# A change to a kernel

A Trainium2 kernel in raw Bass. Each change is traced through the code before it is run; then its result is given, and at the end why.

## The inputs

From the reference program:

~~~python
kernel_name = 'mk_metaformer_d1_conv_nchw384_r4_fc019b'
~~~

The reference program's inputs, by name, type and shape:

~~~text
x: float32 [1, 96, 48, 48]
L0_conv_w_qkv: float32 [288, 96]
L0_conv_b_qkv: float32 [288]
L0_conv_w_dw: float32 [288, 1, 3, 3]
L0_conv_b_dw: float32 [288]
L0_conv_w_proj: float32 [96, 96]
L0_conv_b_proj: float32 [96]
L0_conv_temperature: float32 [8, 1, 1]
L0_conv_a1: float32 [1]
L0_conv_a2: float32 [1]
L0_conv_a3: float32 [1]
L0_conv_a4: float32 [1]
L0_ffn_gate_w: float32 [96, 4]
L0_ffn_gate_b: float32 [4]
L0_ffn_w1: float32 [4, 96, 384]
L0_ffn_b1: float32 [4, 384]
L0_ffn_w2: float32 [4, 384, 96]
L0_ffn_b2: float32 [4, 96]
~~~

## The kernel

This version passes the check below. Parts that the changes do not touch are left out, as marked.

~~~python
import concourse.bass as bass
from concourse import mybir
from contextlib import ExitStack
F32 = mybir.dt.float32
F32R = mybir.dt.float32r
BF16 = mybir.dt.bfloat16
I32 = mybir.dt.int32
ALU = mybir.AluOpType
ACT = mybir.ActivationFunctionType
AX = mybir.AxisListType
C = 96
IMG = 48
TOK = IMG * IMG
POOL = IMG // 2
PIX = POOL * POOL
PAD = POOL + 2
HEADS = 8
DH = C // HEADS
KEEP = (DH // 2, DH * 2 // 3, DH * 3 // 4, DH * 4 // 5)
E = 4
HID = 4 * C
HT = HID // 128
NH = E * HT
CH = 384
NCH = TOK // CH
TPC = CH // 128
NT = TOK // 128
# ... lines 28 to 40 stand in the diff
TURNS_IN_FIRST = ((), (), (), (1,), (2,), (3, 4))
# ... lines 42 to 48 stand in the diff
HB = 3
BANK = 512
TB = PIX // C
HP = PIX // 2
P_QKV = 0
P_PROJ = P_QKV + 3 * C
# ... lines 55 to 61 left out
P_A = P_TEMP + 1
P_B2 = P_A + 4
P_END = P_B2 + E
# ... lines 65 to 67 left out
K_CEN = K_TRI + DH * DH
K_END = K_CEN + XW
# ... lines 70 to 78 left out
def finished(q):
    return tuple(e for e in range(E) if (HT * e + HT - 1) // 2 == q)
# ... lines 81 to 93 left out
    return not is_chunk(c, 0) and p in HIGH_BY_SCALAR
def pairs_until(c, p):
    return (divmod(n, NPAIR) for n in range(c * NPAIR + p + 1))
# ... lines 97 to 107 left out
def is_chunk(c, n):
    return isinstance(c, int) and c == n
def build(nc, x, xt, par, b1, w1, w2, const, gbias, gates, out):
    ctx = ExitStack()
    with ctx:
        def sb(name, shape, dt=F32):
            return ctx.enter_context(nc.sbuf_tensor(name, shape, dt))
        def sem(name):
            return ctx.enter_context(nc.semaphore(name))
        psum = ctx.enter_context(nc.psum_tensor("psum", [128, 8 * BANK], F32))
        def bank(b, rows=C, cols=BANK, at=0):
            return psum[0:rows, b * BANK + at:b * BANK + at + cols]
        xs = sb("xs", [C, TOK])
        pars = sb("pars", [C + 1, P_END])
# ... lines 122 to 126 left out
        w1_hi = sb("w1_hi", [C + 1, E * HID], F32R)
        w1_lo = sb("w1_lo", [C + 1, E * HID], F32R)
        w2s = sb("w2s", [128, NH * C])
# ... lines 130 to 135 left out
        khat = sb("khat", [C, PIX])
# ... lines 137 to 140 left out
        xn_hi = sb("xn_hi", [C + 1, TOK], F32R)
        xn_lo = sb("xn_lo", [C + 1, TOK], F32R)
        var = sb("var", [128, NT])
# ... lines 144 to 149 left out
        qkc = sb("qkc", [C, 2 * PIX])
        qkT = sb("qkT", [C, 2 * PIX])
        vc = sb("vc", [C, PIX])
# ... lines 153 to 159 left out
        sqj = sb("sqj", [C, PIX])
        qpart = sb("qpart", [C, PIX])
        ssq = sb("ssq", [C, 4])
        n2 = sb("n2", [C, 2])
# ... lines 164 to 166 left out
        rnorm = sb("rnorm", [C, 2])
# ... lines 168 to 181 left out
        attT = sb("attT", [C, C])
# ... lines 183 to 192 left out
        gb = sb("gb", [C, E * CH])
        hf = sb("hf", [128, 2 * 2 * CH])
        h_hi = sb("h_hi", [128, HB * 2 * CH], F32R)
        h_whole = sb("h_whole", [128, HB * 2 * CH])
        h_lo = sb("h_lo", [128, HB * 2 * CH], F32R)
        y0 = sb("y0", [C, KEPT * CH])
        yg = sb("yg", [C, E * CH])
        x_in = sem("x_in")
        xt_in = [sem(f"xt_in{i}") for i in range(3)]
        gbias_in = sem("gbias_in")
        par_in, ident_in, cst_in, w1_in, w2_in = sem("par_in"), sem("ident_in"), sem("cst_in"), sem("w1_in"), sem("w2_in")
        ones_set = sem("ones_set")
        idle_set = sem("idle_set")
        dw_split = sem("dw_split")
        kp_split = sem("kp_split")
        lastrow_set, go_set = sem("lastrow_set"), sem("go_set")
        diag_set, qd_set = sem("diag_set"), sem("qd_set")
        qp_split = sem("qp_split")
        w_split = sem("w_split")
        w_high = sem("w_high")
        dve_chain = sem("dve_chain")
        ln = [{n: sem(f"ln{i}_{n}") for n in
               ("stats", "rstd", "by_vector", "by_scalar", "turned", "hi", "lo")} for i in range(2)]
        xn_copied = sem("xn_copied")
        x2_prefilled, x2T_done, raw_taken = sem("x2_prefilled"), sem("x2T_done"), sem("raw_taken")
        wx_mm, wx_set = sem("wx_mm"), sem("wx_set")
        qkv_done, pool_done = sem("qkv_done"), sem("pool_done")
        kconv_done, k_ready = sem("kconv_done"), sem("k_ready")
        qmm_done, qconv_done = sem("qmm_done"), sem("qconv_done")
        vtap_done, v_ready, qtap_done = sem("vtap_done"), sem("v_ready"), sem("qtap_done")
        ssq_done, knorm_done, khat_ready = sem("ssq_done"), sem("knorm_done"), sem("khat_ready")
        qkT_done, qkT_copied = sem("qkT_done"), sem("qkT_copied")
        score_done = sem("score_done")
        nmax_done, exp_done = sem("nmax_done"), sem("exp_done")
        att_ready, attT_done, attT_copied = sem("att_ready"), sem("attT_done"), sem("attT_copied")
        av_done, gelu_o, proj_done, proj_ready = sem("av_done"), sem("gelu_o"), sem("proj_done"), sem("proj_ready")
        x2_ready = sem("x2_ready")
        gsub_done, gexp_done, gate_done = sem("gsub_done"), sem("gexp_done"), sem("gate_done")
        gT_done, gT_copied = sem("gT_done"), sem("gT_copied")
        l1_done, gelu_done, h_split, l2_done = sem("l1_done"), sem("gelu_done"), sem("h_split"), sem("l2_done")
        hi_copied = sem("hi_copied")
# ... lines 234 to 239 stand in the diff
        def padded(g):
            return pooled[:, g * PAD * PAD:(g + 1) * PAD * PAD].rearrange("p (a b) -> p a b", b=PAD)
        def tap(g, t, r0=0, rows=POOL):
            dy, dx = divmod(t, 3)
            return padded(g)[:, r0 + dy:r0 + dy + rows, dx:dx + POOL]
        def by_tile(t):
            return t[:, :].rearrange("p (t e) -> p t e", e=E)
        def per_expert(t):
            return t[:, :].unsqueeze(2).broadcast_to([128, NT, E])
# ... lines 249 to 254 left out
        def x2_tile(k, n=C, at=0):
            b, t = (7, k) if k < TPC else (4 + (k - TPC) // XP, (k - TPC) % XP)
            return bank(b, 128, n, at=t * XW + at)
        def bank_tiles(b):
            return range(TPC) if b == 7 else range(TPC + (b - 4) * XP, TPC + (b - 3) * XP)
        def wait_normalised(engine, tiles):
            for order, which in ((BY_VECTOR_2, "by_vector"), (BY_SCALAR_2, "by_scalar")):
                last = max((order.index(k) + 1 for k in tiles if k in order), default=0)
                if last:
                    engine.wait_ge(ln[1][which], last)
        def tap_of(t, ap, b):
            dy, dx = divmod(t, 3)
            r = b * POOL // 2 + dy
            return ap[:, :].rearrange("p (a b) -> p a b", b=PAD)[:, r:r + POOL // 2, dx:dx + POOL]
        def x2_views(ap, c):
            px = CH // 4
            xv = cols(xs, c).rearrange("p (n f) -> p n f", f=4)
# ... lines 272 to 277 stand in the diff
        def _(sp):
            for i in range(3):
                sp.dma_start(xT[:, xt_part(i)], xt[:, xt_part(i)]).then_inc(xt_in[i], 16)
            sp.wait_ge(xt_in[2], 16)
            sp.dma_start(w1s[0:C, :].rearrange("p (e h) -> p e h", e=E),
                         w1.rearrange("e d h -> d e h")).then_inc(w1_in, 16)
            sp.dma_start(w1s[C:C + 1, :], b1).then_inc(w1_in, 16)
            sp.dma_start(w2s[:, :].rearrange("p (j d) -> p j d", d=C),
                         w2.rearrange("e (t p) d -> p (e t) d", p=128)).then_inc(w2_in, 16)
            sp.dma_start(xs[:, :], x).then_inc(x_in, 16)
            sp.dma_start(gbs[:, :], gbias).then_inc(gbias_in, 16)
            sp.wait_ge(gT_copied, 1)
            sp.dma_start(gates.rearrange("e (t p) -> t e p", p=128), gateT[:, :]).then_inc(gates_out, 16)
            sp.wait_ge(gates_out, 16)
            for c in range(NCH + 1):
                if c < NCH:
                    for e in range(E):
# ... lines 295 to 304 stand in the diff
                return pool.tensor_tensor(dst, src, hi.bitcast(F32), ALU.subtract).then_inc(done, 1)
            pool.memset(pooled[:, :], 0.0).then_inc(ones_set, 1)
            pool.wait_ge(ones_set, 1)
            pool.memset(go[C:C + 1, :], 1.0).then_inc(go_set, 1)
            pool.wait_ge(go_set, 1)
            pool.wait_ge(par_in, 32)
            pool.wait_ge(dw_split, 1)
            low(dw_lo[:, :], pars[0:C, P_DW:P_DW + 27], dw_hi[:, :], dw_split)
            pool.wait_ge(dw_split, 2)
            pool.wait_ge(ident_in, 16)
            def low_diagonal(t):
                pool.tensor_scalar(diag_lo[:, t * C:(t + 1) * C], ident[0:C, 0:C],
                                   dw_lo[:, 9 + t:10 + t].bitcast(F32), None, ALU.mult).then_inc(diag_set, 1)
            for t in range(9):
                low_diagonal(t)
            for t in range(Q_TAPS, 9):
                pool.tensor_scalar(qd_lo[:, t * C:(t + 1) * C], ident[0:C, 0:C],
                                   dw_lo[:, t:t + 1].bitcast(F32), None, ALU.mult).then_inc(qd_set, 1)
            pool.wait_ge(ln[0]["by_vector"], NT - 3 * len(BY_SCALAR))
# ... lines 324 to 332 left out
            pool.wait_ge(x2_prefilled, 1)
            pool.wait_ge(proj_ready, 2)
            pool.wait_ge(raw_taken, 2)
            for c in range(NCH):
# ... lines 337 to 339 left out
                pool.tensor_tensor(xv, xv, pv, ALU.add).then_inc(x2_ready, 1)
            pool.wait_ge(x2_ready, NCH)
            for c in range(NCH):
                for e in range(E if c < NCH - 1 else E - 1):
                    pool.wait_ge(y_gated, c * E + e + 1)
                    if e:
                        pool.wait_ge(acc_done, c * E + e)
                    pool.tensor_tensor(cols(xs, c), cols(xs, c), cols(yg, e), ALU.add).then_inc(acc_done, 1)
        @block.scalar
        def _(act):
            act.dma_start(pars[0:C, :], par[0:C, :]).then_inc(par_in, 16)
            act.dma_start(pars[C:C + 1, :], par[C:C + 1, :]).then_inc(par_in, 16)
# ... lines 352 to 354 left out
            act.activation(dw_hi[:, :], pars[0:C, P_DW:P_DW + 27], ACT.Copy).then_inc(dw_split, 1)
            act.wait_ge(go_set, 1)
            act.activation(xn_lo[C:C + 1, :], go[C:C + 1, :], ACT.Copy, scale=0.0).then_inc(lastrow_set, 1)
            act.wait_ge(ident_in, 16)
            for t in range(9):
                w = P_DW + 9 + t
                act.activation(diag_hi[:, t * C:(t + 1) * C], ident[0:C, 0:C], ACT.Copy,
                               scale=pars[0:C, w:w + 1]).then_inc(diag_set, 1)
            act.wait_ge(wx_mm, 1)
            act.activation(cst[0:C, K_CEN + C:K_END], bank(6, cols=E), ACT.Copy).then_inc(wx_set, 1)
            def normalise(c):
                act.wait_ge(ln[0]["rstd"], 1 if c * TPC < FIRST else 2)
                for k in range(c * TPC, (c + 1) * TPC):
                    act.activation(xnT[:, k * C:(k + 1) * C], xT[:, k * C:(k + 1) * C], ACT.Identity,
                                   scale=seed[:, k:k + 1], bias=nmr[:, k:k + 1]).then_inc(ln[0]["by_scalar"], 1)
            def normalise_x2(k):
                act.activation(xnT[:, k * C:(k + 1) * C], x2_tile(k), ACT.Copy,
                               scale=seed[:, k:k + 1]).then_inc(ln[1]["by_scalar"], 1)
            def copy_turned(c):
                act.wait_ge(ln[0]["turned"], c + 1)
                act.activation(cols(go, c)[0:C], bank(turn_bank(0, c), cols=CH), ACT.Copy).then_inc(xn_copied, 1)
            def take_high(c):
                act.wait_ge(ln[1]["turned"], c + 1)
                act.activation(cols(xn_hi, c)[0:C], bank(turn_bank(1, c), cols=CH), ACT.Copy).then_inc(ln[1]["hi"], 1)
# ... lines 379 to 382 left out
            act.activation(wx[:, :], bank(7, C + 1, XW), ACT.Copy).then_inc(wx_set, 1)
            act.wait_ge(w1_in, 32)
            act.activation(w1_hi[:, :], w1s[:, :], ACT.Copy).then_inc(w_high, 1)
# ... lines 386 to 390 left out
            act.activation(w2_hi[:, :], w2s[:, :], ACT.Copy).then_inc(w_high, 1)
# ... lines 392 to 394 left out
            act.activation(kp_hi[:, :], pooled[:, PAD * PAD:2 * PAD * PAD], ACT.Copy).then_inc(kp_split, 1)
            act.wait_ge(pool_done, Q_POOLED)
            act.activation(qp_hi[:, :], pooled[:, 0:PAD * PAD], ACT.Copy).then_inc(qp_split, 1)
            for t in range(Q_TAPS, 9):
                w = P_DW + t
                act.activation(qd_hi[:, t * C:(t + 1) * C], ident[0:C, 0:C], ACT.Copy,
                               scale=pars[0:C, w:w + 1]).then_inc(qd_set, 1)
            for b in range(2):
                half = slice(PIX + b * HP, PIX + (b + 1) * HP)
                act.wait_ge(kconv_done, b + 1)
# ... lines 405 to 427 stand in the diff
                act.activation(pr[:, b * HP:(b + 1) * HP], bank(1 + 2 * b, cols=HP), ACT.Identity,
                               bias=pars[0:C, P_BPROJ:P_BPROJ + 1]).then_inc(proj_ready, 1)
            take_high(0)
            projection(0)
            projection(1)
            def gelu(c, p):
                act.wait_ge(l1_done, c * NPAIR + p + 1)
                src = psum[:, (p % 2) * 2 * BANK:(p % 2 + 1) * 2 * BANK].rearrange(
                    "p (j n) -> p j n", n=BANK)[:, :, 0:CH]
                if is_whole(c, p):
                    if not (is_chunk(c, 0) and p < HB):
                        act.wait_ge(l2_done, 2 * (c * NPAIR + p - HB + 1))
                    act.activation(cols(h_whole, p % HB, 2 * CH).rearrange("p (j n) -> p j n", n=CH), src,
                                   ACT.Gelu).then_inc(gelu_done, 1)
# ... lines 442 to 444 left out
                if high_by_scalar(c, p):
                    act.wait_ge(l2_done, 2 * (c * NPAIR + p - HB + 1))
                    act.activation(cols(h_hi, p % HB, 2 * CH).rearrange("p (j n) -> p j n", n=CH), src, ACT.Gelu)
                act.activation(cols(hf, p % 2, 2 * CH).rearrange("p (j n) -> p j n", n=CH), src,
                               ACT.Gelu).then_inc(gelu_done, 1)
            def take_gates():
                act.wait_ge(gT_done, 1)
                act.activation(gateT[:, :], bank(5, NT * E, 128), ACT.Copy).then_inc(gT_copied, 1)
            def keep_outputs(c, q):
                for e in finished(q):
                    if c * E + e < KEPT:
                        act.wait_ge(l2_done, c * NH + (e + 1) * HT)
                        act.activation(cols(y0, c * E + e), bank(7 - e % 2, cols=CH), ACT.Identity,
                                       bias=pars[0:C, P_B2 + e:P_B2 + e + 1]).then_inc(y0_done, 1)
            def chunk(c):
                for p in range(NPAIR):
                    gelu(c, p)
                    if is_chunk(c, 0):
# ... lines 463 to 468 left out
                        if p == 3:
                            act.wait_ge(gsub_done, 1)
                            act.activation(ge[:, :], gs[:, :], ACT.Tanh, scale=0.5).then_inc(gexp_done, 1)
                        if p >= LAG:
                            keep_outputs(c, p - LAG)
                    if is_chunk(c, 1):
# ... lines 475 to 478 left out
                        if p < LAG:
                            keep_outputs(0, p - LAG + NPAIR)
            chunk(0)
            chunk(1)
            with act.Fori(2, NCH - 1) as c:
                chunk(c)
            chunk(NCH - 1)
        @block.vector
        def _(dve):
            chain = [0]
            def link(ins, beside=None, step=0):
                chain[0] += 1
                ins.then_inc(dve_chain, 1)
                if beside:
                    beside(step)
# ... lines 494 to 510 stand in the diff
                                  cols(xn_hi, c)[0:C].bitcast(F32), ALU.subtract).then_inc(ln[1]["lo"], 1)
            def split(c, p):
                n = c * NPAIR + p
                dve.wait_ge(gelu_done, n + 1)
                dve.wait_ge(l2_done, 2 * (n - HB + 1))
                h = cols(hf, p % 2, 2 * CH)
                hi, lo = cols(h_hi, p % HB, 2 * CH), cols(h_lo, p % HB, 2 * CH)
# ... lines 518 to 520 left out
                dve.tensor_tensor(lo, h, hi.bitcast(F32), ALU.subtract).then_inc(h_split, 1)
            def second_norm():
                moments = mv[:, :].rearrange("p (t k) -> p t k", k=2)
                done = ln[1]["stats"]
                def statistics(k):
                    dve.wait_ge(x2T_done, k + 1 if k == TPC - 1 else (k + XP - TPC) // XP * XP + TPC)
                    dve.bn_stats(stats[:, k * 6:(k + 1) * 6], x2_tile(k)).then_inc(done, 1)
                def normalise(k):
                    dve.tensor_scalar(xnT[:, k * C:(k + 1) * C], x2_tile(k), seed[:, k:k + 1], None,
                                      ALU.mult).then_inc(ln[1]["by_vector"], 1)
                def scale(z, beside):
                    for k in range(z.start, z.stop):
# ... lines 533 to 539 stand in the diff
                        statistics(TPC + step - 2)
                for k in range(TPC):
                    statistics(k)
                link(scale(slice(0, TPC), beside_first))
                for k in range(TPC):
                    normalise(k)
                dve.tensor_tensor(by_tile(gs)[:, 0:TPC], bank(7, 128, TPC * XW).rearrange(
# ... lines 547 to 554 stand in the diff
                dve.wait_ge(ln[1]["rstd"], 1)
                raw = psum[:, 4 * BANK:7 * BANK].rearrange("p (b n) -> p b n", n=BANK)[:, :, 0:XP * XW].rearrange(
                    "p b (t n) -> p b t n", n=XW)[:, :, :, C:XW]
                rstd = seed[:, TPC:].rearrange("p (b t) -> p b t", t=XP).unsqueeze(3).broadcast_to([128, 3, XP, E])
                dve.tensor_tensor(gs[:, TPC * E:].rearrange("p (b t e) -> p b t e", t=XP, e=E), raw, rstd,
                                  ALU.mult).then_inc(raw_taken, 1)
                for k in BY_VECTOR_2[TPC:]:
                    normalise(k)
            def first_norm():
                moments = mv[:, :].rearrange("p (t k) -> p t k", k=2)
                done = ln[0]["stats"]
# ... lines 566 to 568 left out
                    dve.bn_stats(stats[:, k * 6:(k + 1) * 6], xT[:, k * C:(k + 1) * C]).then_inc(done, 1)
                def normalise(k):
                    dve.tensor_scalar(xnT[:, k * C:(k + 1) * C], xT[:, k * C:(k + 1) * C], mv[:, 2 * k:2 * k + 1],
                                      seed[:, k:k + 1], ALU.subtract, ALU.mult).then_inc(ln[0]["by_vector"], 1)
                def scale(z, beside):
                    for k in range(z.start, z.stop):
# ... lines 575 to 595 stand in the diff
                    for k in range(c * TPC, (c + 1) * TPC):
                        normalise(k)
            def pool(g, h):
                dve.wait_ge(qkv_done, 1 + QKV_ORDER.index((g, 2 * h + 1)))
                b = PAIR_BANK[g, h]
                src = psum[0:C, b * BANK:(b + 2) * BANK].rearrange("p (c n) -> p c n", n=BANK)[:, :, 0:CH].rearrange(
# ... lines 602 to 605 left out
            dve.memset(xn_hi[C:C + 1, :].bitcast(F32), 1.0).then_inc(lastrow_set, 1)
# ... lines 607 to 611 left out
            def whole_tap(g, t, first, o, done):
                w = pars[0:C, P_DW + 9 * g + t:P_DW + 9 * g + t + 1]
                if first:
                    return dve.tensor_scalar(grid(o), tap(g, t), w, pars[0:C, P_BDW + g:P_BDW + g + 1], ALU.mult,
                                             ALU.add)
                dve.wait_ge(done, t)
                return dve.scalar_tensor_tensor(grid(o), tap(g, t), w, grid(o), ALU.mult, ALU.add)
            def v_tap(t):
                whole_tap(2, t, t == 0, vc[:, :], vtap_done).then_inc(vtap_done if t < 8 else v_ready, 1)
            for t in range(KNORM_AT):
                if t < Q_TAPS:
                    whole_tap(0, t, t == 0, qpart[:, :], qtap_done).then_inc(qtap_done, 1)
                v_tap(t)
            def v_beside(step):
# ... lines 626 to 632 stand in the diff
                dve.wait_ge(qmm_done, b + 1)
                q = qkc[:, b * HP:(b + 1) * HP]
# ... lines 635 to 644 stand in the diff
            link(dve.scalar_tensor_tensor(sc_blk[:, :], bank(0, cols=C), rqt[:, 0:1], cst[0:C, K_BLK:K_BLK + C],
                                          ALU.mult, ALU.mult))
            link(dve.tensor_reduce(sc[:, :], sc_blk[:, :].rearrange("p (h d) -> p d h", d=DH), AX.X, ALU.add))
            dve.tensor_reduce(nmax[:, :], sc[:, :], AX.X, ALU.max, negate=True).then_inc(nmax_done, 1)
            other = sc[:, :].unsqueeze(1).broadcast_to([C, DH, DH])
            own = sc[:, :].unsqueeze(2).broadcast_to([C, DH, DH])
            sq3 = lambda t: t[:, :].rearrange("p (i j) -> p i j", j=DH)
            link(dve.tensor_tensor(sq3(ahead), other, own, ALU.subtract))
            link(dve.tensor_tensor(above[:, :], ahead[:, :], cst[0:C, K_TRI:K_TRI + DH * DH], ALU.is_gt))
            link(dve.tensor_reduce(rank[:, :], sq3(above), AX.X, ALU.add))
            dve.wait_ge(exp_done, 1)
            for i, k in enumerate(KEEP):
                ins = dve.scalar_tensor_tensor(kept[:, i * DH:(i + 1) * DH], rank[:, :], float(k), ex[:, :],
                                               ALU.is_lt, ALU.mult, accum_out=ksum[:, i:i + 1])
            link(ins)
            link(dve.reciprocal(coef[:, :], ksum[:, :]))
            link(dve.tensor_tensor(coef[:, :], coef[:, :], pars[0:C, P_A:P_A + 4], ALU.mult))
# ... lines 662 to 665 left out
            dve.tensor_tensor(att_blk[:, :].rearrange("p (h d) -> p h d", d=DH),
                              att[:, :].unsqueeze(1).broadcast_to([C, HEADS, DH]),
                              cst[0:C, K_BLK:K_BLK + C].rearrange("p (h d) -> p h d", d=DH),
                              ALU.mult).then_inc(att_ready, 1)
            dve.wait_ge(attT_done, 1)
            dve.tensor_copy(attT[:, :], bank(1, cols=C)).then_inc(attT_copied, 1)
# ... lines 672 to 678 left out
            def compare_experts():
# ... lines 680 to 688 left out
                dve.tensor_reduce(grank[:, :], g4, AX.X, ALU.add).then_inc(gcompared, 1)
            def weigh_experts():
# ... lines 691 to 701 left out
                dve.tensor_tensor(by_tile(gate), by_tile(gate), per_expert(gsum), ALU.mult).then_inc(gate_done, 1)
            def output(c, e):
                dve.wait_ge(gb_in[e], 16 * c + 16)
                if not is_chunk(c, 0):
                    dve.wait_ge(acc_done, (c - 1) * E + e + 1)
                if is_kept(c, e):
                    dve.wait_ge(y0_done, c * E + e + 1)
                    dve.tensor_tensor(cols(yg, e), cols(y0, c * E + e), cols(gb, e), ALU.mult).then_inc(y_gated, 1)
                else:
                    dve.wait_ge(l2_done, c * NH + (e + 1) * HT)
                    dve.scalar_tensor_tensor(cols(yg, e), bank(7 - e % 2, cols=CH),
                                             pars[0:C, P_B2 + e:P_B2 + e + 1], cols(gb, e),
                                             ALU.add, ALU.mult).then_inc(y_gated, 1)
            def chunk(c):
                for p in range(NPAIR):
                    if is_chunk(c, 1) and p == TURN_GATES_AT + 2:
# ... lines 718 to 720 left out
                    for d, e in gated_now(c, p):
                        output(d, e)
# ... lines 723 to 726 left out
            low_from_bank(2)
            weigh_experts()
            low_from_bank(3)
            low_from_bank(4)
            split(0, NPAIR - 1)
            chunk(1)
# ... lines 733 to 744 stand in the diff
                for _ in range(n):
                    pe.matmul(bank(b, 128), idle_b[:, 0:128], idle_b[:, :], start=True, stop=True)
            def turn_back(i, c):
                if i == 0:
                    if c >= 2:
                        pe.wait_ge(xn_copied, c - 1)
                else:
                    wait_normalised(pe, range(c * TPC, (c + 1) * TPC))
                    if c in (1, 2):
                        wait_normalised(pe, bank_tiles(turn_bank(1, c)))
                    elif c >= 3:
                        pe.wait_ge(ln[1]["lo"], c - 1)
                which = "by_scalar" if c in BY_SCALAR else "by_vector"
                ahead = sum((d in BY_SCALAR) == (c in BY_SCALAR) for d in range(c)) * TPC
                for t in range(TPC):
                    k = c * TPC + t
                    if i == 0:
                        pe.wait_ge(ln[0][which], ahead + t + 1)
                    ins = pe.transpose(bank(turn_bank(i, c), cols=128, at=t * 128), xnT[:, k * C:(k + 1) * C], ident)
                ins.then_inc(ln[i]["turned"], 1)
# ... lines 765 to 791 left out
            def conv(at, taps, w_hi, w_lo, p_hi, p_lo, split, done):
                for b in range(2):
# ... lines 794 to 799 left out
                    for t in taps:
                        ins = pe.matmul(bank(at + b, cols=HP), w_hi[:, t * C:(t + 1) * C], tap_of(t, p_lo, b),
                                        start=False, stop=(t == 8))
                    ins.then_inc(done, 1)
            pe.wait_ge(xn_copied, NCH)
# ... lines 805 to 811 left out
            def turn(g, b):
                for t in range(TB // 2):
                    at = b * HP + t * C
                    src = khat[:, at:at + C] if g else qkc[:, at:at + C]
                    ins = pe.transpose(bank(2 + 4 * g + b, cols=C, at=t * C), src, ident[0:C, 0:C])
                ins.then_inc(qkT_done, 1)
            def prefill(tiles):
                for k in tiles:
                    ins = pe.matmul(x2_tile(k, XW), xs[:, k * 128:(k + 1) * 128], cst[0:C, K_CEN:K_END],
                                    start=k in (0, TPC, TPC + XP, TPC + 2 * XP), stop=False, skip_group_check=True)
                return ins
# ... lines 823 to 849 stand in the diff
                pe.wait_ge(gelu_o, n + 1)
                for k in range(t0, t1):
                    pe.matmul(x2_tile(k, XW), go[:, k * 128:(k + 1) * 128], wx[:, :], start=False, stop=True,
                              skip_group_check=True).then_inc(x2T_done, 1)
            def projection(b):
                pe.matmul(bank(1 + 2 * b, cols=HP), pars[0:C, P_PROJ:P_PROJ + C],
# ... lines 856 to 873 stand in the diff
                    ins = three(bank(2 * (p % 2) + j % 2, 128, CH), w1_hi[:, w], w1_lo[:, w], cols(xn_hi, c),
                                cols(xn_lo, c))
                ins.then_inc(l1_done, 1)
            def output_bank_free(c, e):
                if is_chunk(c, 0) and e < 2:
                    wait_normalised(pe, bank_tiles(7 - e))
                    pe.wait_ge(raw_taken, 1)
                    return
                if is_kept(c, e - 2):
                    pe.wait_ge(y0_done, c * E + e - 1)
                else:
                    pe.wait_ge(y_gated, c * E + e - 1)
            def second_product(c, q):
                if is_whole(c, q):
                    pe.wait_ge(gelu_done, c * NPAIR + q + 1)
                else:
                    pe.wait_ge(h_split, splits(c, q))
                for j in (2 * q, 2 * q + 1):
                    e, t = divmod(j, HT)
                    if t == 0:
                        output_bank_free(c, e)
                    o = bank(7 - e % 2, cols=CH)
                    w = slice(j * C, (j + 1) * C)
                    at = (q % HB) * 2 * CH + (j % 2) * CH
                    if is_whole(c, q):
                        ins = pe.matmul(o, w2s[:, w], h_whole[:, at:at + CH], start=(t == 0), stop=(t == HT - 1))
                    else:
                        ins = three(o, w2_hi[:, w], w2_lo[:, w], h_hi[:, at:at + CH], h_lo[:, at:at + CH],
                                    start=(t == 0), stop=(t == HT - 1))
                    ins.then_inc(l2_done, 1)
            def chunk(c):
                for p in range(NPAIR):
                    if not (is_chunk(c, 0) and p < 2):
                        pe.wait_ge(gelu_done, c * NPAIR + p - 1)
                    if p == 0 and isinstance(c, int) and c:
                        pe.wait_ge(ln[1]["hi"], c + 1)
# ... lines 910 to 916 stand in the diff
                    if is_chunk(c, 1) and p == TURN_GATES_AT:
                        turn_gates()
                    if is_chunk(c, 1) and p == TURN_GATES_AT + 1:
                        turn_back(1, 5)
                    if p >= LAG:
                        second_product(c, p - LAG)
                    elif not is_chunk(c, 0):
                        second_product(c - 1, p - LAG + NPAIR)
            chunk(0)
            chunk(1)
            pe.wait_ge(ln[1]["lo"], NCH)
# ... lines 928 to 935 stand in the diff
    k[:, K_ID:K_ID + 128] = np.eye(128)
    k[:C, K_BLK:K_BLK + C] = np.kron(np.eye(HEADS), np.ones((DH, DH)))
    k[:C, K_CEN:K_CEN + C] = np.eye(C) - 1.0 / C
    k[:, K_TRI:K_TRI + DH * DH] = -np.finfo(np.float32).tiny * np.tril(np.ones((DH, DH)), -1).reshape(-1)
    return k
def kernel(x, L0_conv_w_qkv, L0_conv_b_qkv, L0_conv_w_dw, L0_conv_b_dw, L0_conv_w_proj, L0_conv_b_proj,
# ... lines 942 to 948 left out
    xp = f(f(x).reshape(C, POOL, 2, POOL, 2).transpose(0, 1, 3, 2, 4)).reshape(C, TOK)
# ... lines 950 to 980 left out
~~~

## The check

Each version is built for the chip and then run in the instruction-level simulator with its race detector on. The run must end, and the outputs must be finite and agree with the reference within bounds. A version can fail by a data race, a semaphore race, a deadlock, NaN or inf, wrong values, a read of memory that it has not written, or a refusal by the build. The simulator fills memory that was never written with NaN and refuses most reads of bytes that still belong to an earlier tile.

## Change 1, to the kernel above

~~~diff
--- before.py
+++ after.py
@@ -28,13 +28,16 @@
 HALF = NCH // 2
 NPAIR = NH // 2
 LAG = 2
-IDLE = {"start": 27, "softmax": 2, "turned": 1}
+R_A, R_B, R_D = 1.19462228, 0.8408186804293909, 0.3181392240115599
+R_UNIT = 8.297690914887248
+R_SQ = 1.0 / R_UNIT ** 2
+IDLE = {"start": 27, "softmax": 2}
 BY_SCALAR = (1, 3, 5)
 FIRST = 6
 XT_PARTS = (0, 3, 9, 18)
 XP = 5
 XW = C + E
-GO_PARTS = ((0, 0, 3), (0, 3, 9), (1, 9, 18))
+GO_PARTS = ((0, 0, 3), (2, 3, 9), (3, 9, 18))
 BY_VECTOR_2 = (0, 1, 2, 3, 4, 5, 6, 7, 13, 14, 15, 16, 17)
 BY_SCALAR_2 = (8, 9, 10, 11, 12)
 SCALAR_TILES = {1: (8, 9), 2: (10, 11, 12)}
@@ -42,7 +45,8 @@
 WHOLE = {0: (0, 1, 2, 3, 4), 1: (), NCH - 1: (4, 5)}
 EARLY_WHOLE = len(WHOLE[0]) + len(WHOLE[1])
 HIGH_BY_SCALAR = (0, 1, 2, 3, 4, 5)
-PREFILL = ((3, 4, 5), (6, 7, 8), (9, 10, 11, 12, 0, 1, 2, 13, 14, 15, 16, 17))
+TURN_ORDER = ((0, 0), (1, 0), (1, 1), (0, 1))
+PREFILL = ((3, 4, 5, 6, 7), (8, 9, 10, 11, 12, 0, 1, 2, 13, 14, 15, 16, 17))
 KEPT = 4
 TURN_GATES_AT = 0
 SECOND_CHUNK = {1: ((0, 0), (0, 1)), 2: ((0, 2), (0, 3)), 3: ((1, 0),), 4: ((1, 1),)}
@@ -234,6 +238,7 @@
         gates_out, gb_in = sem("gates_out"), [sem(f"gb_in{e}") for e in range(E)]
         y_gated, acc_done = sem("y_gated"), sem("acc_done")
         y0_done = sem("y0_done")
+        last_l2, last_gated, last_sum = sem("last_l2"), sem("last_gated"), sem("last_sum")
         gcompared = sem("gcompared")
         out_done = sem("out_done")
         block = ctx.enter_context(nc.Block())
@@ -272,6 +277,8 @@
             return xv, cols(ap, c, px).unsqueeze(2).broadcast_to([C, px, 4])
         def xt_part(i):
             return slice(XT_PARTS[i] * C, XT_PARTS[i + 1] * C)
+        def last_half(b):
+            return slice(TOK - CH + b * CH // 2, TOK - CH + (b + 1) * CH // 2)
         def cols(ap, c, n=CH):
             return ap[:, bass.ds(c * n, n)]
         @block.sync
@@ -295,10 +302,13 @@
                         if c:
                             sp.wait_ge(y_gated, (c - 1) * E + e + 1)
                         sp.dma_start(cols(gb, e), gates[e, c * CH:(c + 1) * CH].partition_broadcast(C)).then_inc(gb_in[e], 16)
-                if c:
+                if 0 < c < NCH:
                     sp.wait_ge(acc_done, c * E)
                     sp.dma_start(out[:, (c - 1) * CH:c * CH], cols(xs, c - 1)).then_inc(out_done, 16)
-            sp.wait_ge(out_done, 16 * NCH)
+            for b in range(2):
+                sp.wait_ge(last_sum, b + 1)
+                sp.dma_start(out[:, last_half(b)], xs[:, last_half(b)]).then_inc(out_done, 16)
+            sp.wait_ge(out_done, 16 * (NCH + 1))
         @block.gpsimd
         def _(pool):
             def low(dst, src, hi, done):
@@ -405,23 +415,23 @@
                 act.activation(qkc[:, half], bank(4 + b, cols=HP), ACT.Identity,
                                bias=pars[0:C, P_BDW + 1:P_BDW + 2]).then_inc(k_ready, 1)
                 act.wait_ge(k_ready, b + 1)
-                act.activation(sqj[:, b * HP:(b + 1) * HP], qkc[:, half], ACT.Square,
+                act.activation(sqj[:, b * HP:(b + 1) * HP], qkc[:, half], ACT.Square, scale=1.0 / R_UNIT,
                                accum_out=ssq[:, 1 + 2 * b:2 + 2 * b]).then_inc(ssq_done, 1)
             act.wait_ge(knorm_done, 1)
-            act.activation(khat[:, :], qkc[:, PIX:], ACT.Copy, scale=rnorm[:, 1:2]).then_inc(khat_ready, 1)
-            for g in (1, 0):
-                for b in range(2):
-                    act.wait_ge(qkT_done, 2 * (1 - g) + b + 1)
+            for b in range(2):
+                act.activation(khat[:, b * HP:(b + 1) * HP], qkc[:, PIX + b * HP:PIX + (b + 1) * HP], ACT.Copy,
+                               scale=rnorm[:, 1:2]).then_inc(khat_ready, 1)
+            for i, (g, b) in enumerate(TURN_ORDER):
+                    act.wait_ge(qkT_done, i + 1)
                     act.activation(qkT[:, g * PIX + b * HP:g * PIX + (b + 1) * HP],
                                    bank(2 + 4 * g + b, cols=HP), ACT.Copy).then_inc(qkT_copied, 1)
             act.wait_ge(nmax_done, 1)
             act.activation(ex[:, :], sc[:, :], ACT.Exp, bias=nmax[:, 0:1]).then_inc(exp_done, 1)
-            for b, t0, t1 in GO_PARTS:
-                act.wait_ge(av_done, b + 1)
-                first = t0 * 32 - b * HP
+            for n, (b, t0, t1) in enumerate(GO_PARTS):
+                act.wait_ge(av_done, n + 1)
                 px = (t1 - t0) * 32
                 act.activation(go[0:C, t0 * 128:t1 * 128].rearrange("p (n f) -> p n f", f=4),
-                               bank(2 + b, cols=px, at=first).unsqueeze(2).broadcast_to([C, px, 4]),
+                               bank(b, cols=px).unsqueeze(2).broadcast_to([C, px, 4]),
                                ACT.Gelu).then_inc(gelu_o, 1)
             def projection(b):
                 act.wait_ge(proj_done, b + 1)
@@ -494,17 +504,15 @@
                 dve.wait_ge(dve_chain, chain[0])
             def rsqrt(y, v, nh, t, u, beside=None):
                 dve.tensor_scalar(nh, v, -0.5, None, ALU.mult)
-                link(dve.tensor_scalar(y.bitcast(I32), v.bitcast(I32), -0.5, 1597463007.0, ALU.mult, ALU.add),
+                link(dve.tensor_scalar(y.bitcast(I32), v.bitcast(I32), -0.5, 1595932665.0, ALU.mult, ALU.add),
                      beside, 1)
                 link(dve.tensor_tensor(t, y, y, ALU.mult), beside, 2)
                 link(dve.tensor_tensor(t, t, nh, ALU.mult), beside, 3)
-                dve.scalar_tensor_tensor(y, t, 1.5, y, ALU.add, ALU.mult)
-                link(dve.scalar_tensor_tensor(u, t, 1.5, t, ALU.add, ALU.mult), beside, 4)
-                link(dve.scalar_tensor_tensor(t, t, 1.5, u, ALU.add, ALU.mult), beside, 5)
-                link(dve.scalar_tensor_tensor(y, t, 1.5, y, ALU.add, ALU.mult), beside, 6)
-                link(dve.tensor_tensor(t, y, y, ALU.mult), beside, 7)
-                link(dve.tensor_tensor(t, t, nh, ALU.mult), beside, 8)
-                return dve.scalar_tensor_tensor(y, t, 1.5, y, ALU.add, ALU.mult)
+                dve.scalar_tensor_tensor(y, t, R_A, y, ALU.add, ALU.mult)
+                link(dve.scalar_tensor_tensor(u, t, R_A, t, ALU.add, ALU.mult), beside, 4)
+                link(dve.scalar_tensor_tensor(t, t, R_A, u, ALU.add, ALU.mult), beside, 5)
+                link(dve.scalar_tensor_tensor(u, t, R_B, t, ALU.add, ALU.mult), beside, 6)
+                return dve.scalar_tensor_tensor(y, u, R_D, y, ALU.add, ALU.mult)
             def low_from_bank(c):
                 dve.wait_ge(ln[1]["hi"], c + 1)
                 dve.tensor_tensor(cols(xn_lo, c)[0:C], bank(turn_bank(1, c), cols=CH),
@@ -533,7 +541,7 @@
                         dve.wait_ge(done, k + 1)
                         ins = dve.bn_aggr(mv[:, 2 * k:2 * k + 2], stats[:, k * 6:(k + 1) * 6])
                     link(ins, beside, 0)
-                    link(dve.tensor_scalar(var[:, z], moments[:, z, 1], 1e-5, None, ALU.add))
+                    link(dve.tensor_scalar(var[:, z], moments[:, z, 1], 1e-5, R_SQ, ALU.add, ALU.mult))
                     return rsqrt(seed[:, z], var[:, z], nhalf[:, z], newton[:, z], newton2[:, z], beside)
                 def beside_first(step):
                     if step >= 2:
@@ -547,8 +555,8 @@
                     "p (t n) -> p t n", n=XW)[:, :, C:XW],
                                   seed[:, 0:TPC].unsqueeze(2).broadcast_to([128, TPC, E]),
                                   ALU.mult).then_inc(raw_taken, 1)
-                for k in range(TPC + 7, NT):
-                    if k == NT - 2:
+                for k in range(TPC + 5, NT):
+                    if k == NT - 4:
                         low_from_bank(0)
                     statistics(k)
                 scale(slice(TPC, NT), None).then_inc(ln[1]["rstd"], 1)
@@ -575,21 +583,21 @@
                         dve.wait_ge(done, k + 1)
                         ins = dve.bn_aggr(mv[:, 2 * k:2 * k + 2], stats[:, k * 6:(k + 1) * 6])
                     link(ins, beside, 0)
-                    link(dve.tensor_scalar(var[:, z], moments[:, z, 1], 1e-6, None, ALU.add))
+                    link(dve.tensor_scalar(var[:, z], moments[:, z, 1], 1e-6, R_SQ, ALU.add, ALU.mult))
                     link(rsqrt(seed[:, z], var[:, z], nhalf[:, z], newton[:, z], newton2[:, z], beside))
                     dve.scalar_tensor_tensor(nmr[:, z], moments[:, z, 0], -1.0, seed[:, z], ALU.mult,
                                              ALU.mult).then_inc(ln[0]["rstd"], 1)
                 def beside_first(step):
                     statistics(FIRST + step)
                 def beside_second(step):
-                    if step == 6:
+                    if step == 4:
                         pool(1, 0)
                 for k in range(FIRST):
                     statistics(k)
                 scale(slice(0, FIRST), beside_first)
                 for k in range(TPC):
                     normalise(k)
-                for k in range(FIRST + 9, NT):
+                for k in range(FIRST + 7, NT):
                     statistics(k)
                 scale(slice(FIRST, NT), beside_second)
                 for c in (2, 4):
@@ -626,7 +634,7 @@
                 if KNORM_AT + step < 9:
                     v_tap(KNORM_AT + step)
             dve.wait_ge(ssq_done, 2)
-            link(dve.tensor_scalar(n2[:, 1:2], ssq[:, 1:2], ssq[:, 3:4], 1e-24, ALU.add, ALU.max), v_beside, 0)
+            link(dve.tensor_scalar(n2[:, 1:2], ssq[:, 1:2], ssq[:, 3:4], 1e-24 * R_SQ, ALU.add, ALU.max), v_beside, 0)
             rsqrt(rnorm[:, 1:2], n2[:, 1:2], n2h[:, 1:2], n2t[:, 1:2], n2u[:, 1:2], v_beside).then_inc(knorm_done, 1)
             dve.wait_ge(qtap_done, Q_TAPS)
             for b in range(2):
@@ -635,10 +643,10 @@
                 dve.tensor_tensor(q, bank(b, cols=HP), qpart[:, b * HP:(b + 1) * HP],
                                   ALU.add).then_inc(qconv_done, 1)
                 dve.wait_ge(qconv_done, b + 1)
-                ins = dve.scalar_tensor_tensor(sqj[:, b * HP:(b + 1) * HP], q, 1.0, q, ALU.mult, ALU.mult,
+                ins = dve.scalar_tensor_tensor(sqj[:, b * HP:(b + 1) * HP], q, R_SQ, q, ALU.mult, ALU.mult,
                                                accum_out=ssq[:, 2 * b:2 * b + 1])
             link(ins)
-            link(dve.tensor_scalar(n2[:, 0:1], ssq[:, 0:1], ssq[:, 2:3], 1e-24, ALU.add, ALU.max))
+            link(dve.tensor_scalar(n2[:, 0:1], ssq[:, 0:1], ssq[:, 2:3], 1e-24 * R_SQ, ALU.add, ALU.max))
             link(rsqrt(rnorm[:, 0:1], n2[:, 0:1], n2h[:, 0:1], n2t[:, 0:1], n2u[:, 0:1]))
             link(dve.tensor_tensor(rqt[:, :], rnorm[:, 0:1], pars[0:C, P_TEMP:P_TEMP + 1], ALU.mult))
             dve.wait_ge(score_done, 1)
@@ -733,12 +741,18 @@
             with dve.Fori(2, NCH - 1) as c:
                 chunk(c)
             chunk(NCH - 1)
-            for q in range(NPAIR - LAG, NPAIR):
-                for e in finished(q):
-                    output(NCH - 1, e)
-            dve.wait_ge(y_gated, NCH * E)
-            dve.wait_ge(acc_done, NCH * E - 1)
-            dve.tensor_tensor(cols(xs, NCH - 1), cols(xs, NCH - 1), cols(yg, E - 1), ALU.add).then_inc(acc_done, 1)
+            output(NCH - 1, E - 2)
+            dve.wait_ge(gb_in[E - 1], 16 * NCH)
+            for b in range(2):
+                y = cols(yg, E - 1)[:, b * CH // 2:(b + 1) * CH // 2]
+                dve.wait_ge(last_l2, b + 1)
+                dve.scalar_tensor_tensor(y, bank(6 - 2 * b, cols=CH // 2), pars[0:C, P_B2 + E - 1:P_B2 + E],
+                                         cols(gb, E - 1)[:, b * CH // 2:(b + 1) * CH // 2],
+                                         ALU.add, ALU.mult).then_inc(last_gated, 1)
+                if b == 0:
+                    dve.wait_ge(acc_done, NCH * E - 1)
+                dve.wait_ge(last_gated, b + 1)
+                dve.tensor_tensor(xs[:, last_half(b)], xs[:, last_half(b)], y, ALU.add).then_inc(last_sum, 1)
         @block.tensor
         def _(pe):
             def idle(n, b):
@@ -823,27 +837,23 @@
             pe.wait_ge(x_in, 16)
             pe.wait_ge(wx_set, 2)
             pe.wait_ge(k_ready, 2)
+            for g, b in TURN_ORDER:
+                pe.wait_ge(khat_ready if g else qconv_done, b + 1)
+                turn(g, b)
             prefill(PREFILL[0])
-            pe.wait_ge(khat_ready, 1)
-            for b in range(2):
-                turn(1, b)
-            for b in range(2):
-                pe.wait_ge(qconv_done, b + 1)
-                turn(0, b)
-            prefill(PREFILL[1])
             pe.wait_ge(qkT_copied, 4)
             for j in range(TB):
                 ins = pe.matmul(bank(0, cols=C), qkT[:, j * C:(j + 1) * C], qkT[:, PIX + j * C:PIX + (j + 1) * C],
                                 start=(j == 0), stop=(j == TB - 1))
             ins.then_inc(score_done, 1)
-            prefill(PREFILL[2]).then_inc(x2_prefilled, 1)
+            prefill(PREFILL[1]).then_inc(x2_prefilled, 1)
             idle(IDLE["softmax"], 3)
             pe.wait_ge(att_ready, 1)
             pe.transpose(bank(1, cols=C), att_blk[:, :], ident[0:C, 0:C]).then_inc(attT_done, 1)
             pe.wait_ge(attT_copied, 1)
             pe.wait_ge(v_ready, 1)
-            for b in range(2):
-                pe.matmul(bank(2 + b, cols=HP), attT[:, :], vc[:, b * HP:(b + 1) * HP],
+            for b, t0, t1 in GO_PARTS:
+                pe.matmul(bank(b, cols=(t1 - t0) * 32), attT[:, :], vc[:, t0 * 32:t1 * 32],
                           start=True, stop=True).then_inc(av_done, 1)
             pe.wait_ge(go_set, 1)
             for n, (b, t0, t1) in enumerate(GO_PARTS):
@@ -856,18 +866,30 @@
                           go[0:C, b * 4 * HP:(b + 1) * 4 * HP].rearrange("p (n f) -> p n f", f=4)[:, :, 0],
                           start=True, stop=True).then_inc(proj_done, 1)
             projection(0)
+            projection(1)
             turn_back(1, 0)
-            projection(1)
             def turn_gates():
                 pe.wait_ge(gate_done, 1)
                 pe.wait_ge(ln[1]["lo"], 5)
                 pe.transpose(bank(5, NT * E, 128), gate[:, :], ident).then_inc(gT_done, 1)
-            idle(IDLE["turned"], 0)
             pe.wait_ge(lastrow_set, 2)
-            pe.wait_ge(proj_ready, 1)
+            pe.wait_ge(w_split, 2)
             pe.wait_ge(ln[1]["hi"], 1)
-            pe.wait_ge(ln[1]["lo"], 1)
-            pe.wait_ge(w_split, 2)
+            def opening_products():
+                for high in (True, False):
+                    if not high:
+                        pe.wait_ge(ln[1]["lo"], 1)
+                    for j in range(2):
+                        w = slice(j * 128, (j + 1) * 128)
+                        o = bank(j, 128, CH)
+                        if high:
+                            if j == 1:
+                                pe.wait_ge(proj_ready, 1)
+                            pe.matmul(o, w1_hi[:, w], cols(xn_hi, 0), start=True, stop=False)
+                            pe.matmul(o, w1_lo[:, w], cols(xn_hi, 0), start=False, stop=False)
+                        else:
+                            ins = pe.matmul(o, w1_hi[:, w], cols(xn_lo, 0), start=False, stop=True)
+                ins.then_inc(l1_done, 1)
             def first_product(c, p):
                 for j in (2 * p, 2 * p + 1):
                     w = slice(j * 128, (j + 1) * 128)
@@ -910,7 +932,10 @@
                         pe.wait_ge(ln[1]["lo"], c + 1)
                     if is_chunk(c, 0) and p == 1:
                         pe.wait_ge(proj_ready, 2)
-                    first_product(c, p)
+                    if is_chunk(c, 0) and p == 0:
+                        opening_products()
+                    else:
+                        first_product(c, p)
                     if is_chunk(c, 0):
                         for d in TURNS_IN_FIRST[p]:
                             turn_back(1, d)
@@ -928,8 +953,24 @@
             with pe.Fori(2, NCH - 1) as c:
                 chunk(c)
             chunk(NCH - 1)
-            for q in range(NPAIR - LAG, NPAIR):
-                second_product(NCH - 1, q)
+            def last_product(j, b, at):
+                return pe.matmul(bank(6 - 2 * b, cols=CH // 2), w2s[:, j * C:(j + 1) * C],
+                                 h_whole[:, at + b * CH // 2:at + (b + 1) * CH // 2],
+                                 start=(j == NH - HT), stop=(j == NH - 1))
+            q = NPAIR - LAG
+            at = (q % HB) * 2 * CH
+            pe.wait_ge(gelu_done, NCH * NPAIR - 1)
+            j = 2 * q
+            pe.matmul(bank(7, cols=CH), w2s[:, j * C:(j + 1) * C], h_whole[:, at:at + CH],
+                      start=False, stop=True).then_inc(l2_done, 1)
+            output_bank_free(NCH - 1, E - 1)
+            for b in range(2):
+                last_product(j + 1, b, at + CH)
+            at = ((q + 1) % HB) * 2 * CH
+            pe.wait_ge(gelu_done, NCH * NPAIR)
+            for b in range(2):
+                last_product(j + 2, b, at)
+                last_product(j + 3, b, at + CH).then_inc(last_l2, 1)
 def _constants():
     import numpy as np
     k = np.zeros((128, K_END), np.float32)
~~~

### Trace

1. The diff, hunk by hunk.
 - Constants: R_A, R_B, R_D, R_UNIT and R_SQ are new. IDLE loses "turned". GO_PARTS uses banks 0, 2, 3. TURN_ORDER is new and PREFILL becomes two groups.
 - Three semaphores are new: last_l2, last_gated, last_sum. `last_half` is new.
 - SP: the last output chunk goes out as two half DMAs on last_sum.
 - ACT: Square is scaled, khat is written in halves, the qkT copies are reordered, and Gelu reads one bank per part.
 - DVE: rsqrt is shorter, with scaled variances and norms. `beside` steps now end at 6, and the statistics loops start earlier.
 - DVE tail: output(5,3) becomes two halves from banks 6 and 4.
 - PE: turns, prefill, av split, projection order, opening_products, and a tail with split products.

2. rsqrt algebra. Does the result carry 1/sqrt(v) when v' = v·R_SQ? R_SQ is about 0.014524. The magic number drops by 1530342, or 0.182 of an exponent. A typical t = -0.5·v'·y² is then about -0.388. y1 = y(0.806), and t2 = -0.388·0.65 = -0.252. u = t2(t2+0.8408) = -0.1485, and u+R_D = 0.1697. y1·sqrt(v') = 0.710, and the product is 0.1205 = 1/8.2977. The slope at t2 is 2t+R_B = 0.336, against an ideal 0.336; the second derivative is 2 against 2.0. The final step is of third order and the scale is right.

3. Are the inputs scaled alike? `1e-5, R_SQ, ALU.add, ALU.mult` gives (var+eps)·R_SQ. Square with `scale=1.0 / R_UNIT` gives k²·R_SQ. The query uses `q, R_SQ, q`, and the floors carry R_SQ. All agree. Hazards in rsqrt: y is written unlinked, then two linked ops and a third pass before the final read. u is rewritten only after its reader was linked. This closes.

4. Steps beside rsqrt: 0 to 6, seven in all. The first norm covers statistics 6..12, then the loop starts at FIRST+7 = 13. The second norm covers steps 2..6, tiles 3..7, then starts at 8. pool(1,0) sits at step 4, which exists. v_tap needs KNORM_AT ≥ 2 to reach tap 8; KNORM_AT is in left-out lines, so nothing is concluded from it.

5. Turns. The order (0,0), (1,0), (1,1), (0,1) writes banks 2, 6, 7, 3. Waits are qconv_done 1, khat_ready 1, khat_ready 2, qconv_done 2. turn(1,0) reads khat[0:288], written by the first half copy. ACT copies with qkT_done 1..4 in the same order. DVE reaches qconv_done without needing qkT, so no cycle forms. Prefill[0], tiles 3..7, is bank 4, and k_ready 2 was waited. Prefill[1] starts banks 5, 7, 6 at tiles 8, 0, 13 after qkT_copied 4. Each bank's first tile carries start.

6. av parts: vc columns 0:96, 96:288, 288:576 into banks 0, 2, 3. Bank 0's score was read before att_ready. Banks 2 and 3 were copied by qkT_copied 4. ACT waits av_done 1, 2, 3, for three increments. Projections use banks 1 and 3 after gelu_o 3 and attT_copied. No overlap.

7. Opening products write banks 0 and 1. Bank 0 was read by the first Gelu, covered by gelu_o. Bank 1 waits proj_ready 1. `ln[1]["lo"]` ≥ 1 precedes the xn_lo reads and the p=1 products. Could the order lock? DVE's low_from_bank(0) needs hi 1, ACT needs turned 1, and PE needs tiles 0..2, normalised earlier on DVE. After take_high(0), ACT drains both projections. It closes.

8. PE tail. NH=12, HT=3, NPAIR=6, q=4: j=8 closes e=2 in bank 7, and l2_done reaches 5·12+9 = 69, what output(5,2) waits. j=9,10,11 go to bank 6 (columns 0:192) and bank 4 (columns 192:384). h_whole offsets: q=4 gives 768 and 1152, q=5 gives 1536 and 1920, equal to the old formula. gelu_done 35 and 36 match. `output_bank_free(5, 3)` waits y_gated 22, the reader of bank 6. Bank 4's early readers precede `pe.wait_ge(ln[1]["lo"], NCH)`. last_l2 is incremented by b=0, then b=1, in MATMUL order. Sound.

9. Counts: y_gated now ends at 23. SP's greatest wait on it is 20, and Pool's is 23. acc_done ends at 23; SP's loop stops at 20. out_done ends at 16·7 = 112, matching `16 * (NCH + 1)`. No hang.

10. What went with output(5,3)? The old call had `dve.wait_ge(acc_done, (c - 1) * E + e + 1)` = 4·4+3+1 = 20. It holds the write of yg slot 3 until Pool has finished reading the chunk-4 value there. The new tail waits `gb_in[E - 1]` ≥ 96 and `last_l2` ≥ 1, then writes the first half of `cols(yg, E - 1)`. The `acc_done` ≥ 23 wait stands after that write.

11. Does another path imply acc_done 20?
 - output(5,2) waits acc_done (4·4)+2+1 = 19, Pool's add (4,2), one short.
 - gb_in[3] = 96: SP issues that load after y_gated 20, before its own acc_done 20 wait at c=5.
 - last_l2: PE's chain is gelu_done, l2_done and y_gated 22. y_gated 22 comes from output(5,1), which waits acc_done 18. ACT waits nothing from Pool's adds in the printed lines.
 - y_gated 20 orders Pool's read after the old write of slot 3, in the opposite direction.
 So Pool's `tensor_tensor(cols(xs, 4), ..., cols(yg, 3), ALU.add)` and DVE's write to yg[:, 1152:1344] are unordered. The Trainium overview page states that engines run independently and synchronise only through semaphores.

12. Is the second half guarded? For b=1 the acc_done 23 wait has passed. The sums on xs follow acc_done 23, and each half follows last_gated b+1. Only the first half is exposed.

13. Weighing: arithmetic, banks, counts and the new tail products hold. The lost acc_done 20 wait leaves a write after read on yg between DVE and Pool. Pool would normally have finished in time, so values would likely be right, but a detector that works by ordering should report it. The left-out DVE chunk lines could hold another wait, which is a small reservation. The forecast is a data race on yg.

Verdict before the run: it fails with a data race (chance of passing: 14 in 100).

### Result

The version failed with a data race.

~~~text
RaceCondition: Single-core race (core 0)
WRITE(yg) without proper synchronization with prior op READ(yg) which is Pool instruction #53, but this WRITE is only synchronized with Pool instructions through #52.
Prior Instruction I-224 :  PL TensorTensor wait:S[acc_done]>=19 out=[dt.float32@xs_set+1536:[[2304, 96], [1, 384]]] in=[dt.float32@xs_set+1536:[[2304, 96], [1, 384]], dt.float32@yg_set+1152:[[1536, 96], [1, 384]]] op=AluOpType.add  update:S[acc_done]++1
Current Instruction I-1084 : DVE TensorScalarPtr wait:S[last_l2]>=1 out=[dt.float32@yg_set+1152:[[1536, 96], [1, 192]]] in=[dt.float32@psum_set+3072:[[4096, 96], [1, 192]], dt.float32@pars_set+523:[[524, 96], [1, 1]], dt.float32@gb_set+1152:[[1536, 96], [1, 192]]] op0=AluOpType.add reverse0=False op1=AluOpType.mult reverse1=False apply_transpose=False is_tensor_scalar_addr=False is_scalar_tensor_tensor=True is_tensor_tensor_scan=False negate_second_output=False  update:S[last_gated]++1
~~~

## Trying a fix

Steps 10 and 11 found this fault. Pool #53 is the add waiting `acc_done` ≥ 19; #52 is what `output(5,2)` covers. The write at yg+1152 needs count 20, so `(NCH - 1) * E` must be waited on before the first half; no other printed output loses this wait.

~~~diff
--- before.py
+++ after.py
@@ -744,4 +744,5 @@
             output(NCH - 1, E - 2)
             dve.wait_ge(gb_in[E - 1], 16 * NCH)
+            dve.wait_ge(acc_done, (NCH - 1) * E)
             for b in range(2):
                 y = cols(yg, E - 1)[:, b * CH // 2:(b + 1) * CH // 2]
~~~

The wait for `acc_done` ≥ 20 covers Pool's read of yg slot 3 before either half is written. Pool reaches 20 from `y_gated` 20, which the Vector engine has already supplied, so no cycle arises. All increments of `acc_done` come from Pool in order, and no total changes. The remaining risk is a second fault hidden behind this race, in the output DMAs or the numerical bounds. Chance of passing: 89 in 100.

The patched version passed the check.

The pass confirms that one wait restores the missing order and that no second fault stood behind the race in the simulator; the patched version was not run on a chip. The patch cures the fault: the first half of the last `yg` write now follows Pool's read. It gives up only their overlap, and all of the change stays. The change's hunks were not tested one by one.

## Why change 1 failed

The rule is that a slot may be written again only once its earlier readers on other engines are ordered before the write, by a wait on them or through a chain of waits. It rests on the Trainium overview page: engines are ordered only through semaphores. Before the change, the wait inside `output` protected the slot.

A chip has the same unordered pair; if Pool ran late, its chunk-4 sum could take chunk-5 values. That was not run.

The trace in hindsight. The forecast was right. Steps 10 and 11 decided it, and both hold: the replaced call's wait was lost, and no remaining path supplies it in time.

Step 4 left the v_tap count open, since `KNORM_AT` is not printed. Step 13 kept a doubt about left-out DVE chunk lines. The message settles the second, because it shows DVE ordered with Pool one instruction short. The pass of the patched version settles the first in the simulator, and bears out there the trace's reading of the banks, the counts and the rsqrt fit within the check's bounds.

To carry over. When a loop's last call to a helper is written out by hand, list every wait inside that helper with its value for that trip, and check that each, or another path of waits that implies it, still stands before the first access that it guards, here the first write to the reused slot, and not just before a later one.
